# A change to a kernel

A Trainium2 kernel in raw Bass. Each change is traced through the code before it is run; then its result is given, and at the end why.

## The inputs

From the reference program:

~~~python
kernel_name = 'mk_xattn_ffn_d1_seqx_r4_f5fc03'
~~~

The reference program's inputs, by name, type and shape:

~~~text
x: float32 [8, 256, 512]
ctx_2048: float32 [8, 256, 512]
L0_xattn_Wi: float32 [1536, 16]
L0_xattn_bi: float32 [16]
L0_xattn_Wf: float32 [1536, 16]
L0_xattn_bf: float32 [16]
L0_xattn_ln_scale: float32 [512]
L0_ffn_gate_up_packed: int32 [2816, 64]
L0_ffn_gate_up_scales: float16 [4, 2816]
L0_ffn_down_packed: int32 [512, 176]
L0_ffn_down_scales: float16 [11, 512]
~~~

## The kernel

This version passes the check below. Parts that the changes do not touch are left out, as marked.

~~~python
from contextlib import ExitStack
import concourse.bass as bass
from concourse import mybir
F32 = mybir.dt.float32
F16 = mybir.dt.float16
I32 = mybir.dt.int32
ALU = mybir.AluOpType
ACT = mybir.ActivationFunctionType
AX = mybir.AxisListType
P = 128
B, S, E, NH = 8, 256, 512, 16
DH = E // NH
PAIRS = B // 2
TT = 2 * S // P
KT = E // P
HG = P // DH
I = 1408
FT = I // P
GU = 2 * FT
NW = E // 8
DW = I // 8
BLKS = 2
UNITS = 2 * KT
PX = 1024.0
EPS_LN = 1e-5
EPS = 1e-6
FP4_SCALE = 16384.0
SIGN_MASK = 0x80008000 - (1 << 32)
MAGN_MASK = 0x0E000E00
VAR_MAX = 1e38
RSQRT_START = float(0x5F3759DF)
GROWS = DH + NH
GSIDE = 64
TDEEP = 4
SCORES_AT = tuple(2 * u + 1 for u in range(UNITS))
SCORES = {h: u for u, h in enumerate(SCORES_AT)}
EXPS = {h - 2: u for u, h in enumerate(SCORES_AT) if u}
MASKS = {0: 0, **EXPS}
VALUES = {h + 1: u for u, h in enumerate(SCORES_AT)}
READ_O = {h + 2: u for u, h in enumerate(SCORES_AT)}
ADD = {h + 2: u for u, h in enumerate(SCORES_AT)}
SQUARES = {SCORES_AT[-2] + 3: 0, SCORES_AT[-1] + 3: 1}
SPARE = 19
PARTS = ((0, 1), (2,), (3,))
GU_PREP = {0: range(5), 1: range(5, 7), 2: range(7, 9), 3: range(9, FT)}
DN_PREP = {6: range(4), 7: range(4, 8), 8: range(8, FT)}
DN_WORDS_AT = 2
class Chain:
    def __init__(self, eng, sem):
        self.eng, self.sem, self.per, self.n, self.base = eng, sem, None, 0, 0
    def start(self, p):
        if self.per is None and self.n:
            self.per = self.n
        self.base = 0 if self.per is None else p * self.per
        self.n = 0
    def inc(self, ins):
        ins.then_inc(self.sem, 1)
        self.n += 1
    def wait(self):
        self.eng.wait_ge(self.sem, self.base + self.n)
    def link(self, ins):
        self.inc(ins)
        self.wait()
def xattn_ffn(nc, x, ctx, ctxT, Wi, bi, Wf, bf, ln_scale, gu_packed, gu_scales, dn_packed, dn_scales, out):
# ... lines 65 to 68 left out
    negm_dram = nc.dram_tensor("negm_dram", (2 * NH, S), F32, kind="Internal").ap()
    es = ExitStack()
    with es:
        def sb(name, shape, dt=F32):
            return es.enter_context(nc.sbuf_tensor(name, shape, dt))
        def sem(name):
            return es.enter_context(nc.semaphore(name))
# ... lines 76 to 88 left out
        x_res = sb("x_res", [P, TT, E])
# ... lines 90 to 102 left out
        th = sb("th", [P, 2, TT * P])
# ... lines 104 to 110 left out
        floor = sb("floor", [P, 2, 2, NH])
# ... lines 112 to 117 left out
        hn = sb("hn", [P, 4, TT * NH])
        hr = sb("hr", [P, TT * NH])
        ssq = sb("ssq", [P, TT])
        ms = sb("ms", [P, TT])
        yr = sb("yr", [P, TT])
# ... lines 123 to 138 left out
        osq = dmat[:].rearrange("p a r b c d -> p (a r b c d)")[:, 0:TT * E].rearrange(
            "p (g d) -> p g d", d=DH)
        pf = es.enter_context(nc.psum_tensor("pf", [P, 4, 512], F32))
        pq = es.enter_context(nc.psum_tensor("pq", [P, 3, 512], F32))
        po = es.enter_context(nc.psum_tensor("po", [P, 512], F32))
        pm = pq[:, 2]
        def spare(q, h):
            if isinstance(q, int) and q == PAIRS - 1:
                return h % 2 == 1
            return h == 0 or h % 2 == 1 and h >= SPARE
        def bank(q, h, g):
            if spare(q, h):
                return pq[:, g] if g < 3 else po[:]
            return pf[:, g]
        def bank_y(p, n):
            return pq[:, n % 2]
# ... lines 155 to 160 left out
        s_res = sem("s_res")
# ... lines 162 to 206 left out
        o_read = sem("o_read")
        osq_ready = sem("osq_ready")
        oscaled = sem("oscaled")
        hvar_ready = sem("hvar_ready")
# ... lines 211 to 220 left out
        tsum_ready = sem("tsum_ready")
        acc_ready = sem("acc_ready")
        th_ready = sem("th_ready")
        gg_ready = sem("gg_ready")
        h_ready = sem("h_ready")
        dn_done = sem("dn_done")
        ss_ready = sem("ss_ready")
        ms_ready = sem("ms_ready")
        yr_ready = sem("yr_ready")
        o_ready = sem("o_ready")
        def take_wait(eng):
            eng.sem_inc(waits_taken, 1)
        block = es.enter_context(nc.Block())
        @block.sync
        def _(sp):
            def load_ctx(p):
                if not (isinstance(p, int) and p == 0):
                    sp.wait_ge(st_done, UNITS * p)
                    take_wait(sp)
                    sp.wait_ge(v_ready, TT * p)
                sp.dma_start(ctx_sb[:], ctx_pairs[p]).then_inc(s_ctx, 16)
# ... lines 242 to 253 left out
            def load_x(p):
                sp.dma_start(x_sb[:], x_pairs[p]).then_inc(s_x, 16)
            def keep_residual(q):
                sp.wait_ge(yn_ready, q + 1)
                take_wait(sp)
                sp.wait_ge(x1_ready, 4 * q + 4)
                take_wait(sp)
                sp.dma_start(x_res[:], x_sb[:]).then_inc(s_res, 16)
                sp.wait_ge(s_res, 16 * q + 16)
                take_wait(sp)
            def spread_negm(p):
# ... lines 265 to 276 left out
            def late_negm(p):
                for u in range(4, UNITS):
                    sp.wait_ge(exp_done, 2 * UNITS * p + 2 * u - 6)
                    load_units((u,))
            def load_units(units):
                for u in units:
                    hg, b = u // 2, u % 2
                    r = b * NH + hg * HG
                    sp.dma_start(negm[:, u % 4].rearrange("q h s -> q (h s)"),
                                 negm_dram[r:r + HG, :].rearrange("h s -> (h s)").partition_broadcast(P)
                                 ).then_inc(s_negm[u % 4], 16)
            def store(q, tiles):
                for tt in tiles:
                    sp.wait_ge(o_ready, TT * (q + 1) + tt + 1)
                    sp.dma_start(out_pairs[q][:, tt], x_res[:, tt]).then_inc(s_out, 16)
                if tt == TT - 1:
                    sp.wait_ge(s_out, 16 * TT * q + 16 * TT)
                    take_wait(sp)
            def iteration(p, q, n):
                if q is not None:
                    keep_residual(q)
                if p is not None:
                    load_x(p)
                    late_negm(p)
                    if q is None:
                        load_xg(n, q)
                    if n is not None:
                        load_ctx(n)
                        load_ctxT(n)
                if n is not None and q is not None:
                    load_xg(n, q)
                if n is not None:
                    spread_negm(n)
                if q is not None:
                    store(q, range(TT))
# ... lines 312 to 333 left out
        def _(pool):
            def setup():
                pool.memset(ident[:], 0.0).then_inc(const_ready, 1)
                pool.wait_ge(const_ready, 1)
                pool.affine_select(out=ident[:], in_=ident[:], compare_op=ALU.not_equal, fill=1.0, base=0,
                                   pattern=[[-1, P]], channel_multiplier=1).then_inc(const_ready, 1)
                pool.wait_ge(const_ready, 2)
                pool.tensor_copy(ident16[:], ident[:]).then_inc(const_ready, 1)
                pool.memset(neghalf[:], -0.5).then_inc(const_ready, 1)
                pool.memset(v_sb[:, :, :, DH:DH + 1], 1.0).then_inc(const_ready, 1)
                pool.memset(w_gate[:, :, NH:DH], 0.0).then_inc(const_ready, 1)
                pool.memset(own_rows[:], float(DH) ** -0.5).then_inc(const_ready, 1)
                pool.wait_ge(const_ready, 7)
                pool.affine_select(out=own_rows[:], in_=own_rows[:], compare_op=ALU.is_ge, fill=0.0, base=0,
                                   pattern=[[-DH, HG], [0, DH + 1]], channel_multiplier=1
                                   ).then_inc(const_ready, 1)
                pool.wait_ge(const_ready, 8)
                pool.affine_select(out=own_rows[:], in_=own_rows[:], compare_op=ALU.is_ge, fill=0.0,
                                   base=DH - 1, pattern=[[DH, HG], [0, DH + 1]], channel_multiplier=-1
                                   ).then_inc(const_ready, 1)
                pool.wait_ge(const_ready, 9)
            def rstd1(p):
                pool.wait_ge(var1_ready, p + 1)
                pool.tensor_tensor(rs[:, 0], vv[:, 0], neghalf[:, 0:TT], ALU.pow).then_inc(rstd1_ready, 1)
            def centre_v(p):
                pool.wait_ge(vmean_ready, p + 1)
                pool.wait_ge(s_ctx, 16 * p + 16)
                if not (isinstance(p, int) and p == 0):
                    pool.wait_ge(pv_done, UNITS * p)
                for tt in range(TT):
                    m = vmean[:, 1, tt * NH:(tt + 1) * NH].unsqueeze(2).to_broadcast([P, NH, DH])
                    pool.tensor_tensor(v_sb[:, tt, :, 0:DH],
                                       ctx_sb[:, tt].rearrange("q (h d) -> q h d", d=DH), m, ALU.add
                                       ).then_inc(v_ready, 1)
            def mask(p, u):
# ... lines 369 to 375 left out
                hg, b = u // 2, u % 2
                if u == 0:
                    pool.wait_ge(v_ready, TT * p + TT)
                for half in range(2):
                    pool.wait_ge(mask_done, 2 * UNITS * p + 2 * u + 1 + half)
                    pool.tensor_tensor(vw[:, u % 2, 2 * half:2 * half + 2],
                                       v_sb[:, 2 * b, hg * HG + 2 * half:hg * HG + 2 * half + 2, :],
                                       dmat[:, u % 2, half, 0, :, P - 1:P].to_broadcast([P, 2, DH + 1]), ALU.mult
                                       ).then_inc(vw_ready, 1)
            def post(p):
                if isinstance(p, int) and p == 0:
                    pool.wait_ge(s_const, 16 * 7)
                for tt in range(TT):
                    pool.wait_ge(osq_ready, 2 * p + 1 + tt // 2)
                    o = tok[:, tt, :, 0:DH]
                    pool.tensor_tensor(o, o, ln_row[:].rearrange("q (h d) -> q h d", d=DH), ALU.mult
                                       ).then_inc(ols_ready, 1)
                pool.wait_ge(s_x, 16 * p + 16)
                for tt in range(TT):
                    pool.wait_ge(oscaled, TT * p + tt + 1)
                    xt = x_sb[:, tt].rearrange("q (h d) -> q h d", d=DH)
                    pool.tensor_tensor(xt, xt, tok[:, tt, :, 0:DH], ALU.add).then_inc(x1_ready, 1)
            def norm2(p):
                pool.wait_ge(var2_ready, p + 1)
                pool.tensor_tensor(rs[:, 1], vv[:, 1], neghalf[:, 0:TT], ALU.pow).then_inc(rstd2_ready, 1)
            def sum_t(q, h):
                pool.wait_ge(t_ready, 4 * FT * q + 2 * h + 2)
                pool.wait_ge(acc_ready, 4 * FT * q + 2 * h + 2)
                acc = ffn[:, 4 + 2 * (h % 2) + h // 2 % 2]
                pool.tensor_tensor(acc, acc, ts[:, h % TDEEP, 1], ALU.add).then_inc(tsum_ready, 1)
            def gated(q, j):
                pool.wait_ge(tsum_ready, 2 * FT * q + 2 * j + 2)
                pool.wait_ge(gg_ready, FT * q + j + 1)
                pool.tensor_tensor(hT[:, j], ffn[:, 6 + j % 2], th[:, j % 2], ALU.mult
                                   ).then_inc(h_ready, 1)
            def down(q, part):
                pool.wait_ge(ms_ready, 3 * q + part + 1)
                c = slice(PARTS[part][0], PARTS[part][-1] + 1)
                pool.tensor_tensor(yr[:, c], ms[:, c], neghalf[:, c], ALU.pow).then_inc(yr_ready, 1)
            def iteration(p, q, n):
                for h in range(GU):
                    if q is not None:
                        sum_t(q, h)
                        if h % 2 == 1 and h > 1:
                            gated(q, h // 2 - 1)
                    if p is not None and h in MASKS:
                        mask(p, MASKS[h])
                    if q is None and h == 14:
                        rstd1(n)
                if q is None:
                    post(p)
                    norm2(p)
                    centre_v(n)
                    return
                if q is not None:
                    gated(q, FT - 1)
                if n is not None:
                    rstd1(n)
                if p is not None:
                    post(p)
                    norm2(p)
                if n is not None:
                    centre_v(n)
                if q is not None:
                    down(q, 0)
                    down(q, 1)
                    down(q, 2)
            setup()
            rstd1(0)
            centre_v(0)
            iteration(0, None, 1)
            for p in range(1, PAIRS - 1):
                iteration(p, p - 1, p + 1)
            iteration(PAIRS - 1, PAIRS - 2, None)
            iteration(None, PAIRS - 1, None)
        @block.scalar
        def _(act):
            chain = Chain(act, act_g)
            def read_xT(p):
                for m in range(KT):
                    act.wait_ge(xT_done, KT * p + m + 1)
                    if m == 0 and not (isinstance(p, int) and p == 0):
                        act.wait_ge(qk_done, UNITS * p)
                        act.wait_ge(pv_done, UNITS * p)
                    act.activation(xT[:, m], pq[:, m % 2], ACT.Copy).then_inc(xT_read, 1)
            def softplus(p):
                chain.start(p)
                act.wait_ge(absf_ready, p + 1)
                chain.link(act.activation(lf[:, 1], lf[:, 0], ACT.Exp, scale=-1.0))
                act.activation(lf[:, 2], lf[:, 1], ACT.Ln, bias=1.0).then_inc(softp_ready, 1)
            def floors(p):
                act.wait_ge(aT_ready, p + 1)
                if not (isinstance(p, int) and p == 0):
                    act.wait_ge(hvar_ready, p)
                act.activation(floor[:].rearrange("q b c h -> q c b h"),
                               pm[:, 4 * NH:8 * NH].rearrange("q (c b h) -> q c b h", c=2, b=2),
                               ACT.Exp).then_inc(floor_ready, 1)
                act.activation(decay[:].rearrange("q b h -> q (b h)"), pm[:, 8 * NH:10 * NH], ACT.Exp
                               ).then_inc(floor_ready, 1)
            def exps(p, u, half):
                hg, b = u // 2, u % 2
                if half == 0:
                    act.wait_ge(s_negm[u % 4], 32 * p + 16 * (u // 4) + 16)
                    act.wait_ge(aT_ready, p + 1)
                    if u >= 2:
                        act.wait_ge(pv_done, UNITS * p + u - 1)
                    elif not (isinstance(p, int) and p == 0):
                        act.wait_ge(hvar_ready, p)
                for hh in range(HG // 2):
                    h = 2 * half + hh
                    bh = b * NH + hg * HG + h
                    for c in range(BLKS):
                        last = act.activation(dmat[:, u % 2, half, c, hh], negm[:, u % 4, h, c * P:(c + 1) * P],
                                              ACT.Exp, bias=aT[:, c, bh:bh + 1])
                last.then_inc(exp_done, 1)
            def read_o(p, u):
                hg, b = u // 2, u % 2
                act.wait_ge(pv_done, UNITS * p + u + 1)
                act.activation(tok[:, 2 * b:2 * b + 2, hg * HG:(hg + 1) * HG, :].rearrange(
                                   "q c h d -> q c (h d)"),
                               po[:, 0:2 * HG * (DH + 1)].rearrange("q (c n) -> q c n", c=2),
                               ACT.Copy).then_inc(o_read, 1)
            def squares(p, b):
                act.wait_ge(o_whole, UNITS * p + UNITS - 1 + b)
                act.wait_ge(pv_done, UNITS * p + UNITS - 1 + b)
                g = slice(b * 2 * NH, (b + 1) * 2 * NH)
                act.activation(osq[:, g], tok[:].rearrange("q t h d -> q (t h) d")[:, g, 0:DH], ACT.Square
                               ).then_inc(osq_ready, 1)
            def read_yT(p):
                for n in range(KT):
                    act.wait_ge(yT_done, KT * p + n + 1)
                    if n == 0 and not (isinstance(p, int) and p == 0):
                        act.wait_ge(pu_done, 8 * FT * p)
                    act.activation(yT[:, 0, n], bank_y(p, n), ACT.Copy).then_inc(yh_ready, 1)
            def scale_t(q, h):
                o = h // 2 + h % 2 * FT
                if h >= TDEEP:
                    act.wait_ge(tsum_ready, 2 * FT * q + h - TDEEP + 1)
                for g in range(2):
                    act.wait_ge(pu_done, 8 * FT * q + 4 * h + g + 1)
                    act.activation(ts[:, h % TDEEP, g], bank(q, h, g), ACT.Copy,
                                   scale=gu_scale[:, g * GU + o:g * GU + o + 1]).then_inc(t_ready, 1)
            def tanh(q, j):
                act.wait_ge(tsum_ready, 2 * FT * q + 2 * j + 1)
                if j >= 2:
                    act.wait_ge(h_ready, FT * q + j - 1)
                act.activation(th[:, j % 2], ffn[:, 4 + j % 2], ACT.Tanh, scale=0.5).then_inc(th_ready, 1)
            def down(q, tt):
                act.wait_ge(dn_done, TT * q + tt + 1)
                if tt == 0:
                    act.wait_ge(h_ready, FT * q + FT)
                if tt > 0:
                    act.wait_ge(ss_ready, TT * q + tt)
                act.activation(th[:, 0], pf[:, tt], ACT.Square, accum_out=ssq[:, tt:tt + 1]
                               ).then_inc(ss_ready, 1)
            def read_scales():
                act.wait_ge(sc_done, 1)
                act.activation(gu_scale[:].rearrange("q (g w o) -> q g w o", g=KT, w=2)[:, :, 0],
                               pf[:, 0].bitcast(F16)[:, 0:KT * GU].rearrange(
                                   "q (g w o) -> q g w o", g=KT, w=2)[:, :, 0],
                               ACT.Copy, scale=1.0 / PX).then_inc(sc_ready, 1)
                act.activation(gu_scale[:].rearrange("q (g w o) -> q g w o", g=KT, w=2)[:, :, 1],
                               pf[:, 0].bitcast(F16)[:, 0:KT * GU].rearrange(
                                   "q (g w o) -> q g w o", g=KT, w=2)[:, :, 1],
                               ACT.Copy, scale=0.5 / PX).then_inc(sc_ready, 1)
                act.activation(dn_scale[:], pf[:, 1].bitcast(F16)[:, 0:FT * KT], ACT.Copy,
                               scale=FP4_SCALE).then_inc(sc_ready, 1)
            def prepare(j):
                for n in GU_PREP.get(j, ()):
                    act.wait_ge(gut_done, n + 1)
                    act.activation(gu_val[:, 2 * n:2 * n + 2].rearrange("q o g k -> q (o g k)"),
                                   pf[:, n % 4].bitcast(F16), ACT.Copy, scale=FP4_SCALE).then_inc(gut_read, 1)
                for n in DN_PREP.get(j, ()):
                    act.wait_ge(dnt_done, n + 1)
                    act.activation(w_down[:, n], pf[:, n % 4], ACT.Copy).then_inc(dnt_read, 1)
            def iteration(p, q, n):
                for h in range(GU):
                    if q is not None:
                        scale_t(q, h)
                    elif h % 2 == 0 and h > 0:
                        prepare(h // 2)
                    if p is not None and h in READ_O:
                        read_o(p, READ_O[h])
                    if q is not None:
                        if h % 2 == 1 and h > 1:
                            tanh(q, h // 2 - 1)
                    if p is not None:
                        if h in EXPS:
                            exps(p, EXPS[h], 0)
                            if q is None:
                                exps(p, EXPS[h], 1)
                        if q is not None and h - 1 in EXPS:
                            exps(p, EXPS[h - 1], 1)
                        if h in SQUARES:
                            squares(p, SQUARES[h])
                if q is not None:
                    tanh(q, FT - 1)
                if q is not None:
                    down(q, 0)
                if n is not None:
                    read_xT(n)
                    softplus(n)
                if q is not None:
                    down(q, 1)
                    down(q, 2)
                if q is None:
                    read_yT(p)
                if n is not None:
                    floors(n)
                if p is not None and q is not None:
                    read_yT(p)
                if n is not None:
                    exps(n, 0, 0)
                    exps(n, 0, 1)
                if q is not None:
                    down(q, 3)
            read_xT(0)
            read_scales()
            softplus(0)
            prepare(0)
            floors(0)
            exps(0, 0, 0)
            exps(0, 0, 1)
            iteration(0, None, 1)
            for p in range(1, PAIRS - 1):
# ... lines 601 to 604 left out
        def _(pe):
# ... lines 606 to 715 left out
            def ffn_up(q, h):
# ... lines 717 to 720 left out
                if spare(q, h) and h == 0:
                    pe.wait_ge(xT_read, KT * (q + 2))
                    pe.wait_ge(floor_ready, 2 * (q + 2))
                    pe.wait_ge(o_read, UNITS * (q + 1))
                elif spare(q, h) and (prev < 0 or not spare(q, prev)):
                    pairs = PAIRS if isinstance(q, int) and q == PAIRS - 1 else q + 2
                    pe.wait_ge(prod_done, 2 * UNITS * pairs)
                    pe.wait_ge(later_ready, UNITS * pairs)
                    pe.wait_ge(o_read, UNITS * pairs)
                for g in range(KT):
                    if spare(q, h) and (prev < 0 or not spare(q, prev)):
                        pass
                    elif prev < 0 or spare(q, prev) != spare(q, h):
                        pe.wait_ge(o_ready, TT * q + g + 1)
                    elif g < 2:
                        pe.wait_ge(t_ready, 4 * FT * q + 2 * prev + 1 + g)
                    else:
                        pe.wait_ge(acc_ready, 4 * FT * q + 2 * prev - 1 + g)
                    for part in range(2):
                        last = pe.matmul(bank(q, h, g), gu_val[:, h // 2 + h % 2 * FT, g], yT[:, part, g],
                                         start=(part == 0), stop=(part == 1))
                    last.then_inc(pu_done, 1)
            def down(q, tt, js):
                if tt == 0 and js[0] == 0:
                    pe.wait_ge(t_ready, 4 * FT * (q + 1) - 2)
                if tt == 2 and js[0] == 0:
                    pe.wait_ge(acc_ready, 4 * FT * (q + 1) - 2)
                for j in js:
                    if tt == 0:
                        pe.wait_ge(h_ready, FT * q + j + 1)
                    last = pe.matmul(pf[:, tt], hT[:, j, tt * P:(tt + 1) * P], w_down[:, j],
                                     start=(j == 0), stop=(j == FT - 1))
                if js[-1] == FT - 1:
                    last.then_inc(dn_done, 1)
            def prepare(j):
                if j == 0:
                    pe.wait_ge(const_ready, 6)
                    pe.wait_ge(s_const, 16 * 7)
                    pe.transpose(pf[:, 0].bitcast(F16)[:, 0:KT * GU], sc_raw[:], ident16[0:KT * GU, 0:KT * GU])
                    pe.transpose(pf[:, 1].bitcast(F16)[:, 0:FT * KT], dsc_raw[:],
                                 ident16[0:FT * KT, 0:FT * KT]).then_inc(sc_done, 1)
                for n in GU_PREP.get(j, ()):
# ... lines 763 to 787 left out
            def iteration(p, q, n):
                for h in range(GU):
                    if q is not None:
                        ffn_up(q, h)
                    elif h % 2 == 0 and h > 0:
                        prepare(h // 2)
                    if p is not None:
                        if q is None and h in VALUES and VALUES[h] + 1 < UNITS:
                            scores(p, q, VALUES[h] + 1, 0)
                        if h in VALUES:
                            values(p, q, VALUES[h])
                            if q is None and VALUES[h] + 1 < UNITS:
                                scores(p, q, VALUES[h] + 1, 1)
                                state_sums(p, q, VALUES[h] + 1)
                        if h in SCORES and (q is not None or SCORES[h] == 0):
                            scores(p, q, SCORES[h], 0)
                            state_sums(p, q, SCORES[h])
                            scores(p, q, SCORES[h], 1)
                if q is not None:
                    down(q, 0, range(FT))
                if n is not None:
                    turn_x(n)
                    gate_sums(n)
                if q is None:
                    turn_y(p)
                if q is not None:
                    down(q, 1, range(FT))
                    down(q, 2, range(FT))
                if n is not None:
                    turn_back(n)
                if p is not None and q is not None:
                    turn_y(p)
                if q is not None:
                    down(q, 3, range(FT))
# ... lines 822 to 833 left out
        def _(dve):
            g1, g2, po_steps = Chain(dve, dve_g1), Chain(dve, dve_g2), Chain(dve, dve_p)
            def stats(chain, src, k, tt):
                chain.link(dve.bn_stats(bst[:, k, tt], src))
                take_wait(dve)
                chain.inc(dve.bn_aggr(mv[:, k, tt], bst[:, k, tt]))
            def norm1_sums(p, tiles=range(TT)):
                if tiles[0] == 0:
                    g1.start(p)
                    dve.wait_ge(s_xg, 16 * p + 16)
                for tt in tiles:
                    stats(g1, xg[:, tt], 0, tt)
                if tiles[-1] < TT - 1:
                    return
                g1.wait()
                dve.tensor_scalar(vv[:, 0], mv[:, 0, :, 1], EPS_LN, None, ALU.add).then_inc(var1_ready, 1)
            def norm1(p):
                dve.wait_ge(rstd1_ready, p + 1)
                for tt in range(TT):
                    last = dve.tensor_scalar(xg[:, tt], xg[:, tt], mv[:, 0, tt, 0:1], rs[:, 0, tt:tt + 1],
                                             ALU.subtract, ALU.mult)
                last.then_inc(xn_ready, 1)
            def v_means(p):
                dve.wait_ge(s_ctx, 16 * p + 16)
                g1.link(dve.tensor_reduce(vmean[:, 0], ctx_sb[:].rearrange("q t (h d) -> q (t h) d", d=DH),
                                       AX.X, ALU.add))
                dve.tensor_scalar(vmean[:, 1], vmean[:, 0], -1.0 / DH, None, ALU.mult).then_inc(vmean_ready, 1)
            def gate_rows(p):
                g2.start(p)
                dve.wait_ge(g_done, p + 1)
                if isinstance(p, int) and p == 0:
                    dve.wait_ge(s_const, 16 * 7)
                f = slice(DH, DH + NH)
                f2 = slice(GSIDE + DH, GSIDE + DH + NH)
                g2.link(dve.tensor_scalar(gates[:, 1], pm[f, :], bias_col[f], None, ALU.add))
                g2.link(dve.tensor_tensor(gates[:, 1], pm[f2, :], gates[:, 1], ALU.add))
                dve.scalar_tensor_tensor(lf[:, 0], gates[:, 1], -1.0, gates[:, 1], ALU.mult, ALU.max
                                         ).then_inc(absf_ready, 1)
                g2.link(dve.tensor_scalar(gates[:, 0], pm[0:NH, :], bias_col[0:NH], None, ALU.add))
                g2.link(dve.tensor_tensor(gates[:, 0], pm[GSIDE:GSIDE + NH, :], gates[:, 0], ALU.add))
            def scans(p):
# ... lines 875 to 887 left out
                if not (isinstance(p, int) and p == 0):
                    dve.wait_ge(s_nm, 16 * p)
                dve.tensor_scalar(nm[:], lf[:, 2], -1.0, None, ALU.mult).then_inc(nm_ready, 1)
                dve.wait_ge(nm_ready, p + 1)
                for b in range(2):
# ... lines 893 to 895 left out
                g2.wait()
                dve.scalar_tensor_tensor(am[:, 1], lf[:, 2], -1.0, lf[:, 1], ALU.mult, ALU.subtract
                                         ).then_inc(am_ready, 1)
            def read_a(p):
                dve.wait_ge(back_done, p + 1)
                dve.tensor_copy(aT[:].rearrange("q c n -> q (c n)"), pm[:, 0:4 * NH]).then_inc(aT_ready, 1)
            def products(p, u, halves):
                for half in halves:
# ... lines 904 to 907 left out
                    d = dmat[:, u % 2, half].rearrange("q k h s -> q (k h s)")
                    dve.scalar_tensor_tensor(d, pq[:, 2 * half], float(DH) ** -0.5, d, ALU.mult, ALU.mult
                                             ).then_inc(prod_done, 1)
            def keep_state(p, u):
                dve.wait_ge(st_done, UNITS * p + u + 1)
                dve.tensor_tensor(state[:, u % 2], pq[:, 1, 0:HG * (DH + 1)].rearrange(
                    "q (h d) -> q h d", h=HG), own_rows[:], ALU.mult).then_inc(state_ready, 1)
            def later_part(p, u):
                hg, b = u // 2, u % 2
# ... lines 917 to 919 left out
                dve.tensor_tensor(later[:, u % 2], pq[:, 1, HG * (DH + 1):2 * HG * (DH + 1)].rearrange(
                                      "q (h d) -> q h d", h=HG),
                                  decay[:, b, hg * HG:(hg + 1) * HG].unsqueeze(2).to_broadcast(
                                      [P, HG, DH + 1]), ALU.mult).then_inc(later_ready, 1)
            def add_later(p, u):
                hg, b = u // 2, u % 2
                dve.wait_ge(o_read, UNITS * p + u + 1)
                dve.wait_ge(later_ready, UNITS * p + u + 1)
                o = tok[:, 2 * b + 1, hg * HG:(hg + 1) * HG, :]
                dve.tensor_tensor(o, o, later[:, u % 2], ALU.add).then_inc(o_whole, 1)
            def post(p):
                link = po_steps.link
                po_steps.start(p)
                sums = tok[:].rearrange("q t h d -> q (t h) d")
                dve.wait_ge(o_whole, UNITS * p + UNITS)
                link(dve.scalar_tensor_tensor(hn[:, 0], sums[:, :, DH], -1.0, sums[:, :, DH],
                                              ALU.mult, ALU.max))
                link(dve.tensor_tensor(hn[:, 1], hn[:, 0], floor[:].rearrange("q b c h -> q (b c h)"),
                                       ALU.max))
                link(dve.tensor_scalar(hn[:, 1], hn[:, 1], EPS, None, ALU.add))
                link(dve.tensor_tensor(hn[:, 2], hn[:, 1], hn[:, 1], ALU.mult))
                dve.wait_ge(osq_ready, 2 * p + 2)
                link(dve.tensor_reduce(hn[:, 0], osq, AX.X, ALU.add))
                link(dve.tensor_scalar(hn[:, 1], hn[:, 0], 1.0 / DH, None, ALU.mult))
                dve.scalar_tensor_tensor(hn[:, 3], hn[:, 2], EPS, hn[:, 1], ALU.mult, ALU.add
                                         ).then_inc(hvar_ready, 1)
                dve.wait_ge(hvar_ready, p + 1)
                link(dve.tensor_scalar(hn[:, 3], hn[:, 3], VAR_MAX, None, ALU.min))
                link(dve.tensor_scalar(hn[:, 0].bitcast(I32), hn[:, 3].bitcast(I32), 1, None,
                                       ALU.logical_shift_right))
                link(dve.tensor_scalar(hr[:].bitcast(I32), hn[:, 0].bitcast(I32), -1.0, RSQRT_START,
                                       ALU.mult, ALU.add))
                for _ in range(3):
                    link(dve.tensor_tensor(hn[:, 0], hr[:], hr[:], ALU.mult))
                    link(dve.scalar_tensor_tensor(hn[:, 1], hn[:, 0], -0.5, hn[:, 3], ALU.mult, ALU.mult))
                    link(dve.scalar_tensor_tensor(hr[:], hn[:, 1], 1.5, hr[:], ALU.add, ALU.mult))
                for tt in range(TT):
                    dve.wait_ge(ols_ready, TT * p + tt + 1)
                    o = tok[:, tt, :, 0:DH]
                    r = hr[:, tt * NH:(tt + 1) * NH].unsqueeze(2).to_broadcast([P, NH, DH])
                    dve.tensor_tensor(o, o, r, ALU.mult).then_inc(oscaled, 1)
            def norm2_sums(p):
                for tt in range(TT):
                    dve.wait_ge(x1_ready, TT * p + tt + 1)
                    stats(po_steps, x_sb[:, tt], 1, tt)
                po_steps.wait()
                dve.tensor_scalar(vv[:, 1], mv[:, 1, :, 1], EPS_LN, None, ALU.add).then_inc(var2_ready, 1)
            def norm2(p):
                dve.wait_ge(rstd2_ready, p + 1)
                po_steps.link(dve.tensor_scalar(rk[:], rs[:, 1], PX, None, ALU.mult))
                for tt in range(TT):
                    last = dve.tensor_scalar(yn[:, tt].rearrange("q (w i h) -> q w h i", i=4, h=2),
                                             x_sb[:, tt].rearrange("q (w h i) -> q w h i", i=4, h=2),
                                             mv[:, 1, tt, 0:1], rk[:, tt:tt + 1], ALU.subtract, ALU.mult)
                last.then_inc(yn_ready, 1)
            def low_yT(p):
                for n in range(KT):
                    dve.wait_ge(yh_ready, KT * p + n + 1)
                    dve.tensor_tensor(yT[:, 1, n], bank_y(p, n), yT[:, 0, n], ALU.subtract
                                      ).then_inc(yl_ready, 1)
            def ffn_up(q, h, p, u):
# ... lines 981 to 989 left out
                dve.scalar_tensor_tensor(acc, bank(q, h, 2), gu_scale[:, 2 * GU + o:2 * GU + o + 1],
                                         ts[:, h % TDEEP, 0], ALU.mult, ALU.add).then_inc(acc_ready, 1)
                dve.wait_ge(pu_done, 8 * FT * q + 4 * h + 4)
                dve.wait_ge(acc_ready, 4 * FT * q + 2 * h + 1)
                dve.scalar_tensor_tensor(acc, bank(q, h, 3), gu_scale[:, 3 * GU + o:3 * GU + o + 1],
                                         acc, ALU.mult, ALU.add).then_inc(acc_ready, 1)
                if u is not None:
                    products(p, u, range(2))
                    keep_state(p, u)
            def gate(q, j):
                dve.wait_ge(th_ready, FT * q + j + 1)
                dve.scalar_tensor_tensor(th[:, j % 2], th[:, j % 2], 1.0, ffn[:, 4 + j % 2],
                                         ALU.add, ALU.mult).then_inc(gg_ready, 1)
            def down(q, part):
                tiles = PARTS[part]
                c = slice(tiles[0], tiles[-1] + 1)
                dve.wait_ge(ss_ready, TT * q + tiles[-1] + 1)
                dve.tensor_scalar(ms[:, c], ssq[:, c], 1.0 / E, EPS, ALU.mult, ALU.add).then_inc(ms_ready, 1)
                dve.wait_ge(yr_ready, 3 * q + part + 1)
                dve.wait_ge(s_res, 16 * q + 16)
                for tt in tiles:
                    dve.scalar_tensor_tensor(x_res[:, tt], pf[:, tt], yr[:, tt:tt + 1], x_res[:, tt],
                                             ALU.mult, ALU.add).then_inc(o_ready, 1)
            own = [0]
            def step(ins):
                ins.then_inc(dve_w, 1)
                own[0] += 1
                dve.wait_ge(dve_w, own[0])
            def decode(words, dst, a, bb, i):
                step(dve.tensor_scalar(a, words, 12 - 4 * i, SIGN_MASK, ALU.logical_shift_left,
                                       ALU.bitwise_and))
                if i < 3:
# ... lines 1022 to 1027 left out
                if i == 3:
                    dve.sem_inc(fp4_ready, 1)
            def gate_weights():
                dve.wait_ge(s_const, 16 * 7)
                dve.wait_ge(const_ready, 9)
                dve.tensor_tensor(w_gate[:, KT:2 * KT], w_gate[:, KT:2 * KT], w_gate[:, 2 * KT:3 * KT],
                                  ALU.add).then_inc(wg_ready, 1)
            def prepare_up(j):
                dve.wait_ge(s_words, 32)
                o = slice(j * FT, (j + 1) * FT)
                a, bb = (bits[:, k * FT * NW:(k + 1) * FT * NW].rearrange("q (o w) -> q o w", o=FT)
                         for k in range(2))
                for i in range(4):
                    decode(gu_words[:, o], lambda i: gu_bits[:, o, :, i], a, bb, i)
            def prepare_down(j):
# ... lines 1043 to 1052 left out
                for i in range(4):
                    s = dn_scale[:].rearrange("q (g o) -> q g o", o=KT)[:, :, o]
                    dve.tensor_tensor(
                        dn_f32[:, o].rearrange("q (g w h i) -> q i g w h", g=FT, h=2, i=4)[:, i],
                        dn_fp4[:, o, i], s.unsqueeze(2).unsqueeze(3).to_broadcast([P, FT, 16, 2]),
                        ALU.mult).then_inc(dn32_ready, 1)
            def iteration(p, q, n):
                for h in range(GU):
                    u = SCORES.get(h) if p is not None else None
                    if u is not None and q is None:
                        products(p, u, range(BLKS))
                        keep_state(p, u)
                    if q is not None:
                        ffn_up(q, h, p, u)
                        if h % 2 == 1 and h > 1:
                            gate(q, h // 2 - 1)
                    elif DN_WORDS_AT <= h < DN_WORDS_AT + 8:
                        prepare_down(h - DN_WORDS_AT)
                    if p is not None and h in VALUES:
                        later_part(p, VALUES[h])
                    if p is not None and h in ADD:
                        add_later(p, ADD[h])
                    if q is None and 11 <= h < 11 + TT:
                        norm1_sums(n, (h - 11,))
                    if q is None and h == 11 + TT:
                        norm1(n)
                if q is None:
                    post(p)
                    v_means(n)
                    norm2_sums(p)
                    gate_rows(n)
                    norm2(p)
                    scans(n)
                    low_yT(p)
                    read_a(n)
                    return
                if q is not None:
                    gate(q, FT - 1)
                if n is not None:
                    norm1_sums(n)
                    norm1(n)
                if p is not None:
                    post(p)
                if n is not None:
                    gate_rows(n)
                if p is not None:
                    norm2_sums(p)
                if n is not None:
                    scans(n)
                if p is not None:
                    norm2(p)
                if n is not None:
                    v_means(n)
                    read_a(n)
                if p is not None:
                    low_yT(p)
                if q is not None:
                    down(q, 0)
                    down(q, 1)
                    down(q, 2)
            norm1_sums(0)
            norm1(0)
            v_means(0)
            gate_weights()
            prepare_up(0)
            gate_rows(0)
            scans(0)
            read_a(0)
            prepare_up(1)
            iteration(0, None, 1)
            dve.sem_inc(o_ready, TT)
            for p in range(1, PAIRS - 1):
                iteration(p, p - 1, p + 1)
            iteration(PAIRS - 1, PAIRS - 2, None)
            iteration(None, PAIRS - 1, None)
_INS = ["x", "ctx_2048", "ctx_T", "L0_xattn_Wi", "L0_xattn_bi", "L0_xattn_Wf", "L0_xattn_bf", "L0_xattn_ln_scale",
        "L0_ffn_gate_up_packed", "L0_ffn_gate_up_scales", "L0_ffn_down_packed", "L0_ffn_down_scales"]
def kernel(**inputs):
    import numpy as _np
    import concourse.bacc as _bacc
# ... lines 1133 to 1137 left out
    for name in _INS:
        a = _np.ascontiguousarray(inputs[name])
        arrays[f"in_{name}"] = a
        args.append(nc.dram_tensor(f"in_{name}", a.shape, _mybir.dt.from_np(a.dtype), kind="ExternalInput").ap())
    args.append(nc.dram_tensor("out_0", (B, S, E), F32, kind="ExternalOutput").ap())
# ... lines 1143 to 1146 left out
~~~

## The check

Each version is built for the chip and then run in the instruction-level simulator with its race detector on. The run must end, and the outputs must be finite and agree with the reference within bounds. A version can fail by a data race, a semaphore race, a deadlock, NaN or inf, wrong values, a read of memory that it has not written, or a refusal by the build. The simulator fills memory that was never written with NaN and refuses most reads of bytes that still belong to an earlier tile. The race detector takes semaphore waits and drains, with what follows from them, as order. Queue order serves between TensorE's matmuls and transposes, except in the row-tile case below; on another engine it does not order a compute instruction's write after an earlier compute instruction's read, whatever the distance. It also counts as data races, when nothing orders them, two engines on one PSUM bank and 32-partition quadrant, reads included; two matmuls from different row tiles of one tiling mode into one bank and quadrant; and two Pool instructions in which different Q7 cores both read or both write the same 16 partitions, the cores being counted from each operand's start partition. A wait on an engine's compute instruction covers its earlier compute instructions. Most reads of SBUF or PSUM bytes last written under another tensor's name are refused, padding included.

## Change 1, to the kernel above

~~~diff
--- before.py
+++ after.py
@@ -41,7 +41,6 @@
 ADD = {h + 2: u for u, h in enumerate(SCORES_AT)}
 SQUARES = {SCORES_AT[-2] + 3: 0, SCORES_AT[-1] + 3: 1}
 SPARE = 19
-PARTS = ((0, 1), (2,), (3,))
 GU_PREP = {0: range(5), 1: range(5, 7), 2: range(7, 9), 3: range(9, FT)}
 DN_PREP = {6: range(4), 7: range(4, 8), 8: range(8, FT)}
 DN_WORDS_AT = 2
@@ -227,6 +226,7 @@
         ss_ready = sem("ss_ready")
         ms_ready = sem("ms_ready")
         yr_ready = sem("yr_ready")
+        y_scaled = sem("y_scaled")
         o_ready = sem("o_ready")
         def take_wait(eng):
             eng.sem_inc(waits_taken, 1)
@@ -287,7 +287,7 @@
                                  ).then_inc(s_negm[u % 4], 16)
             def store(q, tiles):
                 for tt in tiles:
-                    sp.wait_ge(o_ready, TT * (q + 1) + tt + 1)
+                    sp.wait_ge(o_ready, TT * q + tt + 1)
                     sp.dma_start(out_pairs[q][:, tt], x_res[:, tt]).then_inc(s_out, 16)
                 if tt == TT - 1:
                     sp.wait_ge(s_out, 16 * TT * q + 16 * TT)
@@ -382,7 +382,7 @@
                                        v_sb[:, 2 * b, hg * HG + 2 * half:hg * HG + 2 * half + 2, :],
                                        dmat[:, u % 2, half, 0, :, P - 1:P].to_broadcast([P, 2, DH + 1]), ALU.mult
                                        ).then_inc(vw_ready, 1)
-            def post(p):
+            def by_ln_scale(p):
                 if isinstance(p, int) and p == 0:
                     pool.wait_ge(s_const, 16 * 7)
                 for tt in range(TT):
@@ -390,6 +390,7 @@
                     o = tok[:, tt, :, 0:DH]
                     pool.tensor_tensor(o, o, ln_row[:].rearrange("q (h d) -> q h d", d=DH), ALU.mult
                                        ).then_inc(ols_ready, 1)
+            def residual1(p):
                 pool.wait_ge(s_x, 16 * p + 16)
                 for tt in range(TT):
                     pool.wait_ge(oscaled, TT * p + tt + 1)
@@ -408,12 +409,20 @@
                 pool.wait_ge(gg_ready, FT * q + j + 1)
                 pool.tensor_tensor(hT[:, j], ffn[:, 6 + j % 2], th[:, j % 2], ALU.mult
                                    ).then_inc(h_ready, 1)
-            def down(q, part):
-                pool.wait_ge(ms_ready, 3 * q + part + 1)
-                c = slice(PARTS[part][0], PARTS[part][-1] + 1)
+            def down_scale(q, tt):
+                pool.wait_ge(ss_ready, TT * q + tt + 1)
+                c = slice(tt, tt + 1)
+                pool.tensor_scalar(ms[:, c], ssq[:, c], 1.0 / E, EPS, ALU.mult, ALU.add).then_inc(ms_ready, 1)
+                pool.wait_ge(ms_ready, TT * q + tt + 1)
                 pool.tensor_tensor(yr[:, c], ms[:, c], neghalf[:, c], ALU.pow).then_inc(yr_ready, 1)
+            def residual2(q, tt):
+                pool.wait_ge(y_scaled, TT * q + tt + 1)
+                pool.wait_ge(s_res, 16 * q + 16)
+                pool.tensor_tensor(x_res[:, tt], x_res[:, tt], th[:, 1], ALU.add).then_inc(o_ready, 1)
             def iteration(p, q, n):
                 for h in range(GU):
+                    if h == 1 and q:
+                        residual2(q - 1, TT - 1)
                     if q is not None:
                         sum_t(q, h)
                         if h % 2 == 1 and h > 1:
@@ -423,7 +432,8 @@
                     if q is None and h == 14:
                         rstd1(n)
                 if q is None:
-                    post(p)
+                    by_ln_scale(p)
+                    residual1(p)
                     norm2(p)
                     centre_v(n)
                     return
@@ -432,14 +442,25 @@
                 if n is not None:
                     rstd1(n)
                 if p is not None:
-                    post(p)
+                    by_ln_scale(p)
+                if q is not None:
+                    down_scale(q, 0)
+                if p is not None:
+                    residual2(q, 0)
+                    residual1(p)
                     norm2(p)
+                    down_scale(q, 1)
+                    residual2(q, 1)
                 if n is not None:
                     centre_v(n)
-                if q is not None:
-                    down(q, 0)
-                    down(q, 1)
-                    down(q, 2)
+                if p is None:
+                    down_scale(q, 1)
+                if q is not None:
+                    down_scale(q, 2)
+                if p is not None:
+                    residual2(q, 2)
+                if q is not None:
+                    down_scale(q, 3)
             setup()
             rstd1(0)
             centre_v(0)
@@ -519,8 +540,10 @@
                 act.wait_ge(tsum_ready, 2 * FT * q + 2 * j + 1)
                 if j >= 2:
                     act.wait_ge(h_ready, FT * q + j - 1)
+                elif j == 1 and q:
+                    act.wait_ge(o_ready, TT * q)
                 act.activation(th[:, j % 2], ffn[:, 4 + j % 2], ACT.Tanh, scale=0.5).then_inc(th_ready, 1)
-            def down(q, tt):
+            def down_squares(q, tt):
                 act.wait_ge(dn_done, TT * q + tt + 1)
                 if tt == 0:
                     act.wait_ge(h_ready, FT * q + FT)
@@ -528,6 +551,11 @@
                     act.wait_ge(ss_ready, TT * q + tt)
                 act.activation(th[:, 0], pf[:, tt], ACT.Square, accum_out=ssq[:, tt:tt + 1]
                                ).then_inc(ss_ready, 1)
+            def down_scaled(q, tt):
+                act.wait_ge(yr_ready, TT * q + tt + 1)
+                if tt > 0:
+                    act.wait_ge(o_ready, TT * q + tt)
+                act.activation(th[:, 1], pf[:, tt], ACT.Copy, scale=yr[:, tt:tt + 1]).then_inc(y_scaled, 1)
             def read_scales():
                 act.wait_ge(sc_done, 1)
                 act.activation(gu_scale[:].rearrange("q (g w o) -> q g w o", g=KT, w=2)[:, :, 0],
@@ -552,6 +580,8 @@
                 for h in range(GU):
                     if q is not None:
                         scale_t(q, h)
+                    if h == 0 and q:
+                        down_scaled(q - 1, TT - 1)
                     elif h % 2 == 0 and h > 0:
                         prepare(h // 2)
                     if p is not None and h in READ_O:
@@ -571,24 +601,31 @@
                 if q is not None:
                     tanh(q, FT - 1)
                 if q is not None:
-                    down(q, 0)
+                    down_squares(q, 0)
                 if n is not None:
                     read_xT(n)
+                if p is not None and q is not None:
+                    down_scaled(q, 0)
+                if n is not None:
                     softplus(n)
                 if q is not None:
-                    down(q, 1)
-                    down(q, 2)
+                    down_squares(q, 1)
+                if p is not None and q is not None:
+                    down_scaled(q, 1)
+                if q is not None:
+                    down_squares(q, 2)
                 if q is None:
                     read_yT(p)
                 if n is not None:
                     floors(n)
                 if p is not None and q is not None:
                     read_yT(p)
+                    down_scaled(q, 2)
                 if n is not None:
                     exps(n, 0, 0)
                     exps(n, 0, 1)
                 if q is not None:
-                    down(q, 3)
+                    down_squares(q, 3)
             read_xT(0)
             read_scales()
             softplus(0)
@@ -731,7 +768,8 @@
                     if spare(q, h) and (prev < 0 or not spare(q, prev)):
                         pass
                     elif prev < 0 or spare(q, prev) != spare(q, h):
-                        pe.wait_ge(o_ready, TT * q + g + 1)
+                        if q > 0:
+                            pe.wait_ge(y_scaled, TT * (q - 1) + g + 1)
                     elif g < 2:
                         pe.wait_ge(t_ready, 4 * FT * q + 2 * prev + 1 + g)
                     else:
@@ -927,21 +965,21 @@
                 dve.wait_ge(later_ready, UNITS * p + u + 1)
                 o = tok[:, 2 * b + 1, hg * HG:(hg + 1) * HG, :]
                 dve.tensor_tensor(o, o, later[:, u % 2], ALU.add).then_inc(o_whole, 1)
-            def post(p):
+            def head_sums(p):
+                po_steps.start(p)
+                dve.wait_ge(osq_ready, 2 * p + 2)
+                po_steps.inc(dve.tensor_reduce(hn[:, 0], osq, AX.X, ALU.add))
+            def head_scale(p):
                 link = po_steps.link
-                po_steps.start(p)
                 sums = tok[:].rearrange("q t h d -> q (t h) d")
                 dve.wait_ge(o_whole, UNITS * p + UNITS)
-                link(dve.scalar_tensor_tensor(hn[:, 0], sums[:, :, DH], -1.0, sums[:, :, DH],
+                link(dve.scalar_tensor_tensor(hn[:, 1], sums[:, :, DH], -1.0, sums[:, :, DH],
                                               ALU.mult, ALU.max))
-                link(dve.tensor_tensor(hn[:, 1], hn[:, 0], floor[:].rearrange("q b c h -> q (b c h)"),
+                link(dve.tensor_tensor(hn[:, 2], hn[:, 1], floor[:].rearrange("q b c h -> q (b c h)"),
                                        ALU.max))
-                link(dve.tensor_scalar(hn[:, 1], hn[:, 1], EPS, None, ALU.add))
-                link(dve.tensor_tensor(hn[:, 2], hn[:, 1], hn[:, 1], ALU.mult))
-                dve.wait_ge(osq_ready, 2 * p + 2)
-                link(dve.tensor_reduce(hn[:, 0], osq, AX.X, ALU.add))
-                link(dve.tensor_scalar(hn[:, 1], hn[:, 0], 1.0 / DH, None, ALU.mult))
-                dve.scalar_tensor_tensor(hn[:, 3], hn[:, 2], EPS, hn[:, 1], ALU.mult, ALU.add
+                link(dve.tensor_scalar(hn[:, 2], hn[:, 2], EPS, None, ALU.add))
+                link(dve.scalar_tensor_tensor(hn[:, 1], hn[:, 2], EPS, hn[:, 2], ALU.mult, ALU.mult))
+                dve.scalar_tensor_tensor(hn[:, 3], hn[:, 0], 1.0 / DH, hn[:, 1], ALU.mult, ALU.add
                                          ).then_inc(hvar_ready, 1)
                 dve.wait_ge(hvar_ready, p + 1)
                 link(dve.tensor_scalar(hn[:, 3], hn[:, 3], VAR_MAX, None, ALU.min))
@@ -1000,16 +1038,11 @@
                 dve.wait_ge(th_ready, FT * q + j + 1)
                 dve.scalar_tensor_tensor(th[:, j % 2], th[:, j % 2], 1.0, ffn[:, 4 + j % 2],
                                          ALU.add, ALU.mult).then_inc(gg_ready, 1)
-            def down(q, part):
-                tiles = PARTS[part]
-                c = slice(tiles[0], tiles[-1] + 1)
-                dve.wait_ge(ss_ready, TT * q + tiles[-1] + 1)
-                dve.tensor_scalar(ms[:, c], ssq[:, c], 1.0 / E, EPS, ALU.mult, ALU.add).then_inc(ms_ready, 1)
-                dve.wait_ge(yr_ready, 3 * q + part + 1)
+            def last_down(q, tt):
+                dve.wait_ge(yr_ready, TT * q + tt + 1)
                 dve.wait_ge(s_res, 16 * q + 16)
-                for tt in tiles:
-                    dve.scalar_tensor_tensor(x_res[:, tt], pf[:, tt], yr[:, tt:tt + 1], x_res[:, tt],
-                                             ALU.mult, ALU.add).then_inc(o_ready, 1)
+                dve.scalar_tensor_tensor(x_res[:, tt], pf[:, tt], yr[:, tt:tt + 1], x_res[:, tt],
+                                         ALU.mult, ALU.add).then_inc(o_ready, 1)
             own = [0]
             def step(ins):
                 ins.then_inc(dve_w, 1)
@@ -1077,7 +1110,8 @@
                     if q is None and h == 11 + TT:
                         norm1(n)
                 if q is None:
-                    post(p)
+                    head_sums(p)
+                    head_scale(p)
                     v_means(n)
                     norm2_sums(p)
                     gate_rows(n)
@@ -1090,9 +1124,12 @@
                     gate(q, FT - 1)
                 if n is not None:
                     norm1_sums(n)
+                if p is not None:
+                    head_sums(p)
+                if n is not None:
                     norm1(n)
                 if p is not None:
-                    post(p)
+                    head_scale(p)
                 if n is not None:
                     gate_rows(n)
                 if p is not None:
@@ -1106,10 +1143,9 @@
                     read_a(n)
                 if p is not None:
                     low_yT(p)
-                if q is not None:
-                    down(q, 0)
-                    down(q, 1)
-                    down(q, 2)
+                if p is None:
+                    for tt in range(TT):
+                        last_down(q, tt)
             norm1_sums(0)
             norm1(0)
             v_means(0)
@@ -1120,7 +1156,6 @@
             read_a(0)
             prepare_up(1)
             iteration(0, None, 1)
-            dve.sem_inc(o_ready, TT)
             for p in range(1, PAIRS - 1):
                 iteration(p, p - 1, p + 1)
             iteration(PAIRS - 1, PAIRS - 2, None)
~~~

### Trace

1. Hunks in order.
- `PARTS` is removed, and semaphore `y_scaled` is added.
- SP `store` waits `o_ready` at `TT*q+tt+1`, no longer `TT*(q+1)+...`.
- Pool `post` is split into `by_ln_scale` and `residual1`. Pool gets `down_scale` (ssq, ms, yr, `ms_ready`, `yr_ready`) and `residual2` (x_res, `th[:, 1]`, `o_ready`), with a call for the last tile moved to h == 1 of the next trip.
- ACT `tanh` gains an `o_ready` wait at j == 1. `down` becomes `down_squares`, and `down_scaled` (pf to `th[:, 1]`, `y_scaled`) is new.
- The ACT loop gains `if h == 0 and q:` between `if q is not None: scale_t` and `elif ...: prepare`. The ACT tail is reordered.
- PE `ffn_up` waits `y_scaled` instead of `o_ready` on the bank switch.
- DVE `post` is split into `head_sums` and `head_scale`, with the hn slots shifted. `down` becomes `last_down`, used only when p is None. The `sem_inc(o_ready, TT)` is removed.

2. `o_ready` counts. Does removing the initial 4 break a wait? For q=0 the tiles are counted 1..4: three `residual2(0, 0..2)` in trip (1,0,2), and the fourth at h=1 of trip (2,1,3). `store(0, ...)` waits for 1,2,3,4. For q=3 DVE supplies 13..16 through `last_down`, and Pool has supplied 12 by h == 1 of that trip. DVE's first increment follows `yr_ready` ≥ 13, from Pool's `down_scale(3, 0)`, which Pool issues after `residual2(2, 3)`; a wait on an engine's compute instruction covers its earlier compute instructions. The numbers close.

3. Does delaying tile 3 deadlock? At q=1, h=0, `spare(1, 0)` is true, so `ffn_up(1, 0)` uses pq and po and waits for `xT_read`, `floor_ready` and `o_read`, all supplied in trip 1. ACT `scale_t(1, 0)` can finish, then `down_scaled(0, 3)` waits `yr_ready` ≥ 4, from the end of Pool's trip 1, and `o_ready` ≥ 3. PE at h=1 waits `y_scaled` ≥ 1..4. Pool's `residual2(0, 3)` at h=1 waits `y_scaled` ≥ 4, and `tanh(1, 1)` at h=5 waits `o_ready` ≥ 4. SP sits in `store(0)` until then, after `spread_negm(2)` has gone out. No cycle shows in the printed lines.

4. Trip tail in (1,0,2). Pool `residual2(0, 0)` precedes `residual1(1)`, and needs `down_scaled(0, 0)`, which ACT places after `read_xT(2)`. That needs DVE `norm1(2)`, which follows `head_sums(1)`, waiting `osq_ready` ≥ 4 from `squares` at h=16 and 18. Pool `down_scale(0, 1)` waits for `norm2(1)`, hence DVE `norm2_sums(1)`, hence `gate_rows(2)`, none of which needs ACT's `down_scaled(0, 1)`. The order closes.

5. `th[:, 1]`: `down_scaled(0, 0)` overwrites it after `down_squares(0, 0)`, which waits `h_ready` ≥ 11. That covers Pool's `gated(0, 9)`, the last reader. Later tiles wait `o_ready`, so `residual2` has read the slot. Closed.

6. Pool `down_scale`: both operands are SBUF columns. It waits `ss_ready` before ssq, and `ms_ready` before the pow reads ms. Column tt is disjoint from the next tile's accumulator column. Legal and ordered.

7. DVE hn: `head_sums` counts the reduce into `hn[:, 0]` without waiting. The next `link` in `head_scale` waits for the full count, so `hn[:, 0]` is complete before it is read. The new factor is `EPS * hn2 * hn2`, and the last line adds `hn0 / DH`, the same formula as before. Closed.

8. ACT loop, now as Python parses it:
~~~
if q is not None:
    scale_t(q, h)
if h == 0 and q:
    down_scaled(q - 1, TT - 1)
elif h % 2 == 0 and h > 0:
    prepare(h // 2)
~~~
Formerly the `elif` hung on `if q is not None`, so `prepare` ran on ACT only when q was None. Which condition guards it now? Only `h == 0 and q`, which is false for every h > 0. So in trip (1, 0, 2), and in each later one, ACT runs `prepare(1)` at h=2, `prepare(2)` at h=4, `prepare(3)` at h=6, and `prepare(6..8)` at h=12, 14, 16.

9. Does such a call block? `prepare(1)` runs n = 5, 6 and waits `gut_done` ≥ 6, 7. Trip (0, None, 1) ran the same `prepare(1)` on ACT under those waits, so they are already met. The instructions therefore issue, with no guard for the new trip.

10. What do they touch at q=0, h=2? `spare(0, 2)` is false (h is even and not 0), so `bank(0, 2, g)` is `pf[:, g]`. PE writes pf banks 0..3, each with two matmuls (start, stop) and one `pu_done` increment. `scale_t(0, 2)` waits `pu_done` up to 4*2+1+1 = 10, which covers g=0 and g=1 only. Then `prepare(1)` with n=6 reads `pf[:, 2]` through `ACT.Copy`. The matmul into `pf[:, 2]` at g=2 increments `pu_done` to 11, which ACT does not await. ACT's read and PE's write of the same bank and all quadrants are unordered. The Trainium skill says the hardware does not arbitrate such a pair and raises a collision error.

11. Could another wait cover it? PE's wait before g=2 is `acc_ready` of the previous h, a DVE count; it says nothing about ACT's `prepare` read. PE's next write of `pf[:, 1]` at h=3 waits `t_ready` of h=2, incremented in `scale_t` before `prepare`'s n=5 read of `pf[:, 1]`, so that read is not covered either. The extra `gut_read` increments are awaited by no printed line of `ffn_up` (lines 717 to 720 are left out, but only `prepare` on PE uses the transposes).

12. The destination also: n=6 writes `gu_val[:, 12:14]`. At h=3 PE reads `gu_val[:, 1 + 11]` = index 12 as its stationary operand, with no wait on ACT's `prepare`. That is a second unordered pair. The bytes written are matmul results reinterpreted as F16, so weights would also be destroyed: n=5 overwrites indices 10 and 11, and `prepare(6..8)` overwrites all of `w_down`. Wrong values, possibly non-finite, follow, but later, at the outputs.

13. Weighing. The semaphore arithmetic, the delayed last tile, the hn shuffle and the `th[:, 1]` reuse all close. The re-attached `elif` does not: from trip (1, 0, 2) at h=2 on, ACT reads pf banks that PE is writing and rewrites `gu_val` that PE is reading, with nothing ordering either pair on any schedule. The race detector should meet this before any output is compared. The forecast is a data race, with corrupted weights behind it.

Verdict before the run: it fails with a data race (chance of passing: 3 in 100).

### Result

The version produced NaN or inf.

~~~text
NonfiniteError: pf has 2079 nan elements, 1.586151123046875%
~~~

## Trying a fix

Steps 8 to 12 found this fault. The message's 2079 elements at 1.586% make 131072, or 128 * 1024: one pf bank read as F16 by the repeated `prepare` of step 10, over FP32 matmul results. NaN stopped the run before the forecast race was reported.

~~~diff
--- before.py
+++ after.py
@@ -583,5 +583,5 @@
                     if h == 0 and q:
                         down_scaled(q - 1, TT - 1)
-                    elif h % 2 == 0 and h > 0:
+                    elif q is None and h % 2 == 0 and h > 0:
                         prepare(h // 2)
                     if p is not None and h in READ_O:
~~~

With `q is None` in the `elif`, `prepare` runs on ACT only in trip (0, None, 1), beside PE's own calls, and `gu_val` and `w_down` stay intact. The delayed `down_scaled` stays in place. No count changes. In trip (None, 3, None), `scale_t(3, 0)` needs only banks 0 and 1, so `y_scaled` can still reach 12 for bank 3. The remaining risk is a race or wait in left-out lines that the NaN hid. Chance of passing: 88 in 100.

The patched version passed the check.

The run confirms that guarding the `elif` with `q is None` cures the fault and gives up no part of the change; the patched version was not run on a chip. Two statements of the forecast are false. "only in trip (0, None, 1)" leaves out `prepare(0)`, which ACT calls before that trip. "No count changes" overlooks `gut_read` and `dnt_read`, whose extra increments go away. Leaving `down_scaled` in place was tested only with the whole change.

## Why change 1 failed

An `elif` belongs to the `if` directly before it, by Python's grammar. Before the change that was `if q is not None:`, so ACT could reach `prepare` in the loop only when q was None, while `pf` held the transposes that it expects.

In trip (1, 0, 2), at h=2, ACT reaches `prepare(1)` after `scale_t(0, 2)`. With n=5 it reads `pf[:, 1]`, the fp32 result of `ffn_up(0, 2)`, for which `scale_t` has already waited (`pu_done` ≥ 10). The low half of an fp32 word has near-random bits, so seen as F16 about 1 in 32 falls in the NaN pattern. That the message comes from this read is likely; it gives no index.

A chip would compute with wrong weights (not run): by the code, the stray calls overwrite `gu_val` with matmul results misread as F16, and later `w_down` with what `pf` then holds, read as fp32.

The trace in hindsight. Steps 8 to 10 found the cause; the ranking in steps 12 and 13 went wrong. Step 12 said "possibly non-finite, follow, but later, at the outputs", assuming without a check that non-finite values are met only at the outputs. The message shows the check applied to an operand as it is read.

Step 10 went straight to n=6 and `pf[:, 2]`, skipping n=5, which ACT issues first. For n=5, `act.wait_ge(pu_done, 8 * FT * q + 4 * h + g + 1)` at g=1 makes the matmul into `pf[:, 1]` complete and ordered before the read. What follows needs no race: over a full bank of fp32 words seen as F16, a NaN pattern is nearly certain. Step 12 even noted the reinterpretation, but did not ask what the source read itself would contain.

The pairs in steps 10 to 12 remain faults in the failing version by the code, not reported in its run: n=6 against the matmul into `pf[:, 2]`, PE's rewrite of `pf[:, 1]` at h=3, and `gu_val[:, 12:14]`. The patched version has none of them, since these calls are gone.

To carry over. When an `if` is inserted between an `if` and its `elif`, work out which condition now guards the `elif`, then take the first instruction that it newly lets through and ask what bits its source holds, under the dtype it reads, before ranking races that come after it.
